# A change to a kernel

A Trainium2 kernel in raw Bass. Each change is traced through the code before it is run; then its result is given, and at the end why.

## The inputs

The reference program's inputs, by name, type and shape:

~~~text
x: float32 [6250, 256]
src: int32 [206250]
dst: int32 [206250]
L0_gnn_W: float32 [256, 256]
L0_gnn_att_src: float32 [4, 64]
L0_gnn_att_dst: float32 [4, 64]
L0_gnn_bias: float32 [256]
L0_ffn_ln_w: float32 [256]
L0_ffn_ln_b: float32 [256]
L0_ffn_W: float32 [256, 256]
L0_ffn_b: float32 [256]
~~~

## The kernel

This version passes the check below. Parts that the changes do not touch are left out, as marked.

~~~python
import itertools
import concourse.bass as bass
from concourse import mybir
from contextlib import ExitStack
F32 = mybir.dt.float32
I32 = mybir.dt.int32
I16 = mybir.dt.int16
U32 = mybir.dt.uint32
BF16 = mybir.dt.bfloat16
ALU = mybir.AluOpType
ACT = mybir.ActivationFunctionType
AX = mybir.AxisListType
N, C, H, HID = 6250, 256, 4, 64
E_IN = 206250
P = 128
NT = -(-N // P)
NODES = P * NT
FULL = N // NT
REST = N - FULL * NT
assert FULL == P - 1
HR = HID + 1
SUMS = H * HR
ROW = SUMS + H
# ... lines 24 to 26 left out
EPAD = P * CW
E_LAST = E_IN - (P - 1) * CW
assert 0 < E_LAST <= CW
R = 4
TURNS = STEPS // R
assert TURNS * R == STEPS
L = T + 1
FLY = 6
LATE = STEPS - 5
SB = 403
NSB = EPAD // SB
assert NSB * SB == EPAD and NSB == 4 * P and CW == 4 * SB
NS = NT + 1
BATCH = [0, 2, 5, *range(10, NS + 1, 5)]
assert BATCH[-1] == NS
RL = 14
QT = 7
NQ = NT // QT
assert NQ * QT == NT
NEG = -1.0e30
SLOPE = 0.2
EPS = 1e-5
PAD_DST = 8191
ITERS = 30
CH = 2
NC = -(-NT // CH)
# ... lines 53 to 58 stand in the diff
        self.eng, self.sem, self.base, self.n, self.reg = eng, sem, 0, 0, 0
    def add(self, ins):
        self.n += 1
        return ins.then_inc(self.sem, 1)
    def mark(self):
        return self.base + self.n
    def wait(self, mark=None):
        self.eng.wait_ge(self.sem, self.reg + (self.mark() if mark is None else mark))
def turns(eng, count, body, chain=None, written=1):
# ... lines 68 to 70 left out
    if written == count:
# ... lines 72 to 75 left out
    with eng.Fori(written, count) as i:
# ... lines 77 to 79 left out
    if chain:
        assert chain.n == per
        chain.base, chain.n, chain.reg = chain.base + per * (count - written), 0, 0
def back(i, u, lag, ring):
    turns_back = (max(lag - u, 0) + ring - 1) // ring
    if isinstance(i, int) and i < turns_back:
        return None
    return i - turns_back, u - lag + turns_back * ring
def schedule(stages, ring):
    def body(i):
        for u in range(ring):
            for stage, lag in stages:
                at = back(i, u, lag, ring)
                if at:
                    stage(*at)
# ... lines 95 to 98 left out
            if lag > extra:
                k = steps + extra - lag
                stage(k // ring, k % ring)
def part_tiles(b):
    return b * QT, (b + 1) * QT
def wait_count(eng, sem, count):
# ... lines 105 to 116 stand in the diff
def build(nc, x, src, dst, gW, att_src, att_dst, gbias, ln_w, ln_b, fW, fb, out):
    dram = dict(
        srcp=nc.dram_tensor("srcp", (EPAD,), U32).ap(),
        dstp=nc.dram_tensor("dstp", (NSB, SB), I16).ap(),
        haug=nc.dram_tensor("haug", (NODES, ROW), F32).ap(),
        adn=nc.dram_tensor("adn", (NODES, 2 * H), F32).ap(),
        adz=nc.dram_tensor("adz", (EPAD + NODES, H), F32).ap(),
        sums=nc.dram_tensor("sums", (EPAD + 1, ROW), F32).ap(),
    )
    with ExitStack() as ctx:
        sb = lambda name, shape, dt=F32: ctx.enter_context(nc.sbuf_tensor(name, shape, dt))
        sem = lambda name: ctx.enter_context(nc.semaphore(name))
        res = dict(
            ident=sb("ident", [P, P]),
            ones=sb("ones", [P, P]),
            X=sb("X", [P, NT, C]),
            half_neg=sb("half_neg", [P, NT]),
            bst=sb("bst", [P, NT, 6]),
            mv=sb("mv", [P, NT, 2]),
            ve=sb("ve", [P, NT]),
            rstd=sb("rstd", [P, NT]),
            nmr=sb("nmr", [P, NT]),
            adsum=sb("adsum", [P, NT, 2 * H]),
            eself=sb("eself", [P, NT, H]),
            end_idx=sb("end_idx", [P, NT], U32),
            e1_idx=sb("e1_idx", [P, 1], U32),
            maskneg=sb("maskneg", [P, P]),
            tail=sb("tail", [P, ROW]),
            WT=sb("WT", [P, 2, C]),
            b100=sb("b100", [P, C]),
        )
        *attend, s_merged = attention(nc, sem, res, dram, x, src, dst, gW, att_src, att_dst, gbias, ln_w, ln_b, fW, fb)
        iterate = scan_ffn(nc, sem, res, dram, out, s_merged)
        with nc.Block() as block:
            @block.sync
            def _(sp):
                attend[0](sp)
                iterate[0](sp)
# ... lines 155 to 170 left out
def attention(nc, sem, res, dram, x, src, dst, gW, att_src, att_dst, gbias, ln_w, ln_b, fW, fb):
    ident, ones, X, mv, rstd, ve = (res[n] for n in ("ident", "ones", "X", "mv", "rstd", "ve"))
    bst, half_neg, adsum, eself = (res[n] for n in ("bst", "half_neg", "adsum", "eself"))
    end_idx, e1_idx, maskneg, WT, b100 = (res[n] for n in ("end_idx", "e1_idx", "maskneg", "WT", "b100"))
    tail = res["tail"]
    srcp, dstp, haug, adn, adz, sums = (dram[n] for n in ("srcp", "dstp", "haug", "adn", "adz", "sums"))
    WID = ROW + 2 * H
    ZR = (EPAD + NODES) // P
    assert ZR * P == EPAD + NODES
    with ExitStack() as ctx:
        sb = lambda name, shape, dt=F32: ctx.enter_context(nc.sbuf_tensor(name, shape, dt))
# ... lines 182 to 200 left out
        part = sb("part", [P, 1])
# ... lines 202 to 218 left out
        where = sb("where", [P, 2, NT])
# ... lines 220 to 228 left out
        ends = [0, *itertools.accumulate((2 * C, 2 * WID, 2 * WID, 2 * C, 4 * C))]
# ... lines 230 to 258 left out
        psum = ctx.enter_context(nc.psum_tensor("psum", [P, 8 * 512], F32))
# ... lines 260 to 268 left out
        s_x = [sem(f"s_x{b}") for b in range(NQ)]
# ... lines 270 to 286 left out
        s_scat = [sem(f"s_scat{q}") for q in range(FLY)]
# ... lines 288 to 308 left out
        s_g = [sem(f"s_g{q}") for q in range(FLY)]
# ... lines 310 to 335 left out
        def gathered(eng, k):
            for q in range(FLY):
                eng.wait_ge(s_g[q], 16 * (((k + 1) * T - q + FLY - 1) // FLY))
        def sync_prepare(sp):
            sp.wait_ge(s_dpad, 1)
            for p0, p1 in ((0, 112), (112, P - 1)):
                sp.dma_start(D[p0:p1, :], dst[p0 * CW:p1 * CW].rearrange("(p c) -> p c", c=CW)).then_inc(s_d, 16)
            sp.dma_start(D[P - 1:P, 0:E_LAST], dst[(P - 1) * CW:E_IN].rearrange("(a c) -> a c", a=1)).then_inc(s_d, 16)
            sp.wait_ge(s_d16, 1)
            sp.dma_start(dstp.rearrange("(p b) c -> p (b c)", p=P), D16[:, :]).then_inc(s_dstp, 16)
# ... lines 346 to 352 stand in the diff
                sp.dma_start(adz.rearrange("(p c) h -> p (c h)", p=P)[:, q * ZR:(q + 1) * ZR],
                             raw[:, 0:ZR // 4 + 1, :].rearrange("p c h -> p (c h)")[:, 0:ZR]).then_inc(s_adz0, 16)
            sp.wait_ge(s_pads, 1)
            even = E_IN // P * P
            sp.dma_start(srcp[0:even].rearrange("(p c) -> p c", p=P), src[0:even].rearrange("(p c) -> p c", p=P)).then_inc(s_misc, 16)
            sp.dma_start(srcp[even:E_IN].rearrange("(a c) -> a c", a=1), src[even:E_IN].rearrange("(a c) -> a c", a=1)).then_inc(s_misc, 16)
            sp.dma_start(srcp[E_IN:EPAD].rearrange("(a c) -> a c", a=1), pads[:, :]).then_inc(s_misc, 16)
            sp.dma_start(sums[EPAD:EPAD + 1, :], nullrow[:, :]).then_inc(s_misc, 16)
            for b in range(NQ):
# ... lines 362 to 367 left out
        def load_idx(sp, k):
            u = k % R
            if k >= R:
                gathered(sp, k - R)
            sp.dma_start(idx[:, u, :], srcp.rearrange("(p c) -> p c", c=CW)[:, k * T:(k + 1) * T]).then_inc(s_idx[u], 16)
        def sync_attend(sp):
            for k in range(R, STEPS + R):
# ... lines 375 to 377 left out
                sp.dma_start(sums[0:EPAD, :].rearrange("(p c) f -> p c f", c=CW)[:, (k - R) * T:(k - R + 1) * T, :],
                             G[:, k % R, :, :]).then_inc(s_st[k % R], 16)
        def scalar_prepare(act):
# ... lines 381 to 387 left out
            with nc.allow_non_contiguous_dma(reason="a bias as a column"):
                act.dma_start(fbc[:, :], fb.rearrange("(k p) -> p k", p=P)).then_inc(s_wf, 16)
            def count_blocks(i):
                if i >= JB:
                    act.wait_ge(s_sign, i - JB + 1)
                nc.scalar.activation(junk1[:, i % JB, :], ps_last[:, :], ACT.Sign, bias=nid_half[:, i:i + 1], scale=-1.0,
                                     accum_out=sign1[:, i:i + 1]).then_inc(s_sign, 1)
            def copy_x(t):
# ... lines 396 to 398 left out
                nc.scalar.activation(xT[:, t % 2, :, :], ps_xt[t % 2][:, 0:C].rearrange("p (k n) -> p k n", k=2),
                                     ACT.Copy).then_inc(s_xtc, 1)
            def logits(t):
                act.wait_ge(s_h, t + 1)
                act.wait_ge(s_rstd, t + 1)
                nc.scalar.activation(adsum[:, t, :], ps_h[t % HB][:, ROW:WID], ACT.Copy, scale=rstd[:, t:t + 1]).then_inc(s_adsum, 1)
# ... lines 405 to 408 left out
            for i0, i1 in zip(BATCH, BATCH[1:]):
                for i in range(i0, i1):
                    count_blocks(i)
                act.wait_ge(s_sign, i1)
                nc.scalar.activation(cidx[:, i0:i1], sign1[:, i0:i1], ACT.Copy, scale=0.5, bias=NSB / 2).then_inc(s_cidx, 1)
# ... lines 414 to 418 left out
        def scalar_attend(act):
# ... lines 420 to 445 left out
            for h in range(H):
                wait_count(act, s_fill, h - 1)
                nc.scalar.activation(ps_fill[h % 2], raw[:, :, h], ACT.Copy).then_inc(s_head, 1)
# ... lines 449 to 459 left out
            nc.scalar.activation(tail[:, :], G[:, R - 1, T - 1, :], ACT.Copy).then_inc(s_tail, 1)
        def gpsimd_prepare(pool):
# ... lines 462 to 470 left out
            g.memset(X[96:P, REST:NT, :], 0.0).then_inc(s_xpad, 1)
# ... lines 472 to 474 left out
            ch.wait()
            g.memset(nullrow[:, SUMS:ROW], NEG).then_inc(s_pads, 1)
            ch.add(g.memset(half_neg[:, :], -0.5))
            def find_row(i):
# ... lines 479 to 484 left out
                pool.indirect_dma_start(out=LR[:, i % RL, :], out_offset=None, in_=dstp[:, :],
                                        in_offset=bass.IndirectOffsetOnAxis(ap=cidx[:, i:i + 1], axis=0),
                                        ).then_inc(s_lr[i % RL], 16)
            def root(b):
                t0, t1 = b * QT, (b + 1) * QT
                pool.wait_ge(s_stats, b + 1)
                ch.wait()
                g.tensor_tensor(rstd[:, t0:t1], ve[:, t0:t1], half_neg[:, t0:t1], ALU.pow).then_inc(s_rstd, QT)
# ... lines 493 to 499 left out
            for t in range(NT):
                pool.wait_ge(s_adsum, t + 1)
                wait_count(pool, s_scat[t % FLY], 16 * (t // FLY))
                pool.indirect_dma_start(out=adz[:, :], out_offset=bass.IndirectOffsetOnAxis(ap=begin_idx[:, t:t + 1], axis=0),
                                        in_=adsum[:, t, 0:H], in_offset=None).then_inc(s_scat[t % FLY], 16)
            pool.wait_ge(s_adn, 16)
            pool.indirect_dma_start(out=ad0[:, :], out_offset=None, in_=adn[:, :],
                                    in_offset=bass.IndirectOffsetOnAxis(ap=first_idx[:, 0:1], axis=0)).then_inc(s_ad0, 16)
        def gpsimd_attend(pool):
            pool.wait_ge(s_hst[0], 16 * ((NQ + 1) // 2))
            pool.wait_ge(s_hst[1], 16 * (NQ // 2))
            for k in range(STEPS):
# ... lines 512 to 516 left out
                for t in range(T):
                    n = k * T + t
                    wait_count(pool, s_g[n % FLY], 16 * (n // FLY))
                    pool.indirect_dma_start(
                        out=G[:, u, t, :], out_offset=None, in_=haug[:, :],
                        in_offset=bass.IndirectOffsetOnAxis(ap=idx[:, u, t:t + 1], axis=0),
                    ).then_inc(s_g[n % FLY], 16)
        def vector_prepare(dve):
# ... lines 525 to 538 left out
            ch.wait()
# ... lines 540 to 544 left out
            ch.wait()
# ... lines 546 to 555 left out
            ch.wait()
            for k in range(2):
                for a in range(2):
                    last = v.tensor_reduce(W2[:, k, SUMS + a * H:SUMS + (a + 1) * H],
                                           wprod[:, k, a, :].rearrange("p (h f) -> p h f", h=H),
                                           axis=AX.X, op=ALU.add)
# ... lines 562 to 567 left out
            ch.wait()
# ... lines 569 to 576 left out
            def stats(t):
                b = t // QT
                if t % QT == 0:
                    dve.wait_ge(s_x[b], 48 if t < REST else 32)
                ins = v.bn_stats(bst[:, t, :], X[:, t, :])
                if t % QT == QT - 1:
                    ch.add(ins)
                    ch.wait()
                    t0, t1 = b * QT, (b + 1) * QT
                    for t in range(t0, t1):
                        last = v.bn_aggr(mv[:, t, :], bst[:, t, :])
                    ch.add(last)
                    ch.wait()
                    v.tensor_scalar(ve[:, t0:t1], mv[:, t0:t1, 1], EPS, None, ALU.add).then_inc(s_stats, 1)
            def rows(t):
# ... lines 592 to 595 left out
                v.scalar_tensor_tensor(out=hrow[:, b % 2, t % QT, :], in0=ps_h[t % HB][:, 0:ROW], scalar=rstd[:, t:t + 1],
                                       in1=brow[:, :], op0=ALU.mult, op1=ALU.add).then_inc(s_hrow, 1)
# ... lines 598 to 605 left out
            for t in range(NT + LAG):
# ... lines 607 to 610 left out
                if t == NS - 1:
# ... lines 612 to 614 left out
                    ch.wait()
                    ch.add(v.tensor_scalar(begin[:, :], begin[:, :], SB * (NSB / 2.0), None, ALU.add))
                    ch.wait()
# ... lines 618 to 621 left out
                    ch.wait()
                    ch.add(v.tensor_tensor(where[:, :, :], where[:, :, :], some[:, :].unsqueeze(1).to_broadcast([P, 2, NT]), ALU.mult))
                    ch.wait()
# ... lines 625 to 627 left out
                    ch.wait()
                    v.tensor_copy(begin_idx[:, :], where[:, 0, :]).then_inc(s_begin, 1)
# ... lines 630 to 634 left out
            ch.wait()
            v.tensor_scalar(ZC[:, :], KEEP[:, :], -1.0, -NEG, ALU.add, ALU.mult).then_inc(s_init, 1)
            ch.add(v.scalar_tensor_tensor(out=e1[:, :], in0=part[:, :], scalar=float(CW), in1=e1[:, :],
                                          op0=ALU.mult, op1=ALU.add))
            ch.wait()
            v.tensor_scalar(e1_idx[:, :], e1[:, :], -1.0, None, ALU.add)
            ch.add(v.tensor_scalar(meq[:, :], ps_last[:, 3 * P:4 * P], first[:, :], None, ALU.is_equal))
            ch.wait()
            ch.add(v.tensor_tensor(meq[:, :], meq[:, :], tri[:, :], ALU.mult))
            ch.wait()
# ... lines 645 to 652 left out
            ch.wait()
            v.tensor_reduce(rowmean[:, :], fWr[:, :, :], axis=AX.X, op=ALU.add)
            ch.add(v.tensor_reduce(bcol[:, :], wprod[:, :, 0, :], axis=AX.X, op=ALU.add))
            ch.wait()
            v.tensor_scalar(rowmean[:, :], rowmean[:, :], 1.0 / C, None, ALU.mult)
            ch.add(v.tensor_tensor(bcol[:, :], bcol[:, :], fbc[:, :], ALU.add))
            ch.wait()
# ... lines 660 to 670 left out
            for h in range(H):
                dve.wait_ge(s_head, h + 1)
                v.tensor_tensor_scan(AD[:, h, :], KEEP[:, :], ps_fill[h % 2], 0.0, ALU.mult, ALU.add).then_inc(s_fill, 1)
        def vector_attend(dve):
            ch = Chain(dve, s_datt)
            v = nc.vector
            done = {"lz": 0, "msg": 0}
# ... lines 678 to 685 left out
            def logit_leaky(k):
                u = k % R
                ch.wait(done["z"])
# ... lines 689 to 691 left out
            def max_forward(k):
                u = k % R
                ch.wait(done["lz"])
# ... lines 695 to 698 left out
            def max_backward(k):
                u = k % R
                ch.wait(done["fw"])
# ... lines 702 to 705 left out
            def below_max(k):
                u = k % R
                ch.wait(max(done["bm"], done["msg"]))
                v.tensor_tensor(el[:, k % 2, :], lz[:, u, :], bm[:, u, :], ALU.subtract).then_inc(s_el, 1)
# ... lines 710 to 719 left out
            def carry_in(k):
                ch.wait(done["msg"])
# ... lines 722 to 728 left out
            def sums_of(k, h):
                if h == 0:
                    ch.wait(done["msg"])
                    wait_count(dve, s_rows, k - 1)
                v.tensor_tensor_scan(RS[:, k % 2, h, :, :].rearrange("p f t -> p (f t)"), keep[:, k % 2, :, :].rearrange("p f t -> p (f t)"),
                                     ps_m[:, h, :, :].rearrange("p f t -> p (f t)"), 0.0, ALU.mult, ALU.add).then_inc(s_sums, 1)
            for k in range(STEPS):
                logit_sum(k)
                sums = 0 < k <= LATE
# ... lines 738 to 748 left out
        def tensor_prepare(pe):
# ... lines 750 to 757 left out
            def transposes(t):
                if t % QT == 0:
                    pe.wait_ge(s_x[t // QT], 48 if t < REST else 32)
# ... lines 761 to 788 left out
        def gpsimd_fix(pool):
            for u in range(R):
                pool.wait_ge(s_st[u], TURNS * 16)
            pool.indirect_dma_start(out=last_row, out_offset=None, in_=sums[:, :],
                                    in_offset=bass.IndirectOffsetOnAxis(ap=e1_idx[:, 0:1], axis=0)).then_inc(s_e1, 16)
            pool.wait_ge(s_fixed, 1)
            pool.indirect_dma_start(out=sums[:, :], out_offset=bass.IndirectOffsetOnAxis(ap=e1_idx[:, 0:1], axis=0),
                                    in_=fixed, in_offset=None).then_inc(s_merged, 16)
        def scalar_fix(act):
# ... lines 798 to 800 left out
            nc.scalar.activation(twT.rearrange("p h q -> p (h q)"), ps_twT, ACT.Copy).then_inc(s_twc, 1)
# ... lines 802 to 815 left out
        def vector_fix(dve):
            ch = Chain(dve, s_dfix)
            v = nc.vector
            heads = lambda ap: ap[:, 0:SUMS].rearrange("p (h f) -> p h f", h=H)
# ... lines 820 to 826 left out
            ch.wait()
            v.tensor_reduce(tmax, tm, axis=AX.X, op=ALU.max).then_inc(s_tmax, 1)
            dve.wait_ge(s_tmax, 1)
            v.tensor_tensor(tm, tm, tmax.unsqueeze(2).to_broadcast([P, H, P]), ALU.subtract).then_inc(s_tlog, 1)
            dve.wait_ge(s_e1, 16)
            ch.add(v.tensor_tensor(emax, tmax, last_row[:, SUMS:ROW], ALU.max))
            ch.wait()
            v.tensor_tensor(ediff[:, 0, :], last_row[:, SUMS:ROW], emax, ALU.subtract)
            v.tensor_tensor(ediff[:, 1, :], tmax, emax, ALU.subtract).then_inc(s_ediff, 1)
            v.tensor_copy(fixed[:, SUMS:ROW], emax)
            dve.wait_ge(s_escale, 1)
            v.tensor_tensor(heads(fixed), heads(last_row), escale[:, 0, :].unsqueeze(2).to_broadcast([P, H, HR]), ALU.mult)
            dve.wait_ge(s_tsum, 1)
            ch.add(v.tensor_tensor(heads(earlier), heads(ps_tsum), escale[:, 1, :].unsqueeze(2).to_broadcast([P, H, HR]), ALU.mult))
            ch.wait()
            v.tensor_tensor(fixed[:, 0:SUMS], fixed[:, 0:SUMS], earlier[:, 0:SUMS], ALU.add).then_inc(s_fixed, 1)
        def sync(sp):
            sync_prepare(sp)
            with nc.allow_non_contiguous_dma(reason="a step's indices of each partition"):
                for k in range(R):
                    load_idx(sp, k)
                for q in range(FLY):
                    sp.wait_ge(s_scat[q], 16 * ((NT - q + FLY - 1) // FLY))
# ... lines 850 to 867 left out
        return sync, gpsimd, scalar, vector, tensor, s_merged
def scan_ffn(nc, sem, res, dram, out, s_merged):
    ident, mv, rstd, nmr, ve, bst, half_neg = (res[n] for n in ("ident", "mv", "rstd", "nmr", "ve", "bst", "half_neg"))
    X, WT, b100, eself, end_idx = (res[n] for n in ("X", "WT", "b100", "eself", "end_idx"))
    haug, sums = dram["haug"], dram["sums"]
# ... lines 873 to 885 stand in the diff
        den = sb("den", [P, 2, QT, H])
        part = sb("partw", [P, 2, 2, QT, H])
        cst = sb("cst", [P, U, CH, 6])
# ... lines 889 to 900 stand in the diff
        s_S = [sem(f"s_S{q}") for q in range(FLY)]
        s_below = sem("s_below")
# ... lines 903 to 908 stand in the diff
        s_x1var = sem("s_x1var")
        s_x1root = sem("s_x1root")
        s_norm = sem("s_norm")
        s_aff = sem("s_aff")
        s_tanh = sem("s_tanh")
# ... lines 914 to 917 left out
        s_xp = sem("s_xp")
        s_h2T = sem("s_h2T")
        s_prod = sem("s_prod")
        s_dffn = sem("s_dffn")
        s_bn = sem("s_bn")
# ... lines 923 to 957 stand in the diff
        def gpsimd(pool):
# ... lines 959 to 994 stand in the diff
                g.tensor_tensor(r100[:, u, 0:w], cve[:, u, 0:w], half_neg[:, 0:w], ALU.pow).then_inc(s_r, 1)
            iterate(pool, turn)
            for q in range(ALL - 3, ALL):
                root(q, q % U, tiles(LAST, q - (ALL - U)))
        def scalar(act):
# ... lines 1000 to 1027 stand in the diff
                wait_count(act, s_ve, q + 1 - U)
                nc.scalar.activation(h2[:, u, 0:w * C], h1[:, u, 0:w * C], ACT.Silu, scale=1.0 / HS).then_inc(s_silu, 1)
            def copy_t(q, u, w):
# ... lines 1031 to 1064 stand in the diff
        def vector(dve):
            dve.wait_ge(s_merged, 16)
            ch = Chain(dve, s_dffn)
# ... lines 1068 to 1085 stand in the diff
                ch.add(v.reciprocal(den[:, i, :, :], den[:, i, :, :]))
                ch.wait()
                v.tensor_tensor(part[:, i, :, :, :], share[:, i, :, :, :],
# ... lines 1089 to 1123 stand in the diff
                    last = v.bn_stats(cst[:, u, a, :], h2[:, u, a * C:(a + 1) * C])
                last.then_inc(s_bn, 1)
            def moments(q, u, w):
                dve.wait_ge(s_bn, 2 * q + 1)
                dve.nop(nofuse=True)
                for a in range(w):
                    last = v.bn_aggr(cmv[:, u, a, :], cst[:, u, a, :])
                last.then_inc(s_bn, 1)
            def variance(q, u, w):
                dve.wait_ge(s_bn, 2 * q + 2)
                wait_count(dve, s_r, q + 1 - U)
                v.tensor_scalar(cve[:, u, 0:w], cmv[:, u, 0:w, 1], EPS, 1.0 / (HS * HS), ALU.add, ALU.mult).then_inc(s_ve, 1)
            def affine(q, j, u, a, w):
                if a == 0:
                    dve.wait_ge(s_prod, q + 1)
# ... lines 1139 to 1158 stand in the diff
                    if u < lead:
                        moments(*ahead)
# ... lines 1161 to 1201 stand in the diff
                    last = nc.tensor.transpose(ps_x[XB[u]][:, n * P:(n + 1) * P], h2[:, u, n * P:(n + 1) * P], ident[:, :])
# ... lines 1203 to 1209 stand in the diff
                    for k in range(2):
                        last = nc.tensor.matmul(ps_g[u][:, a * C:(a + 1) * C], h2T[:, u, (a * 2 + k) * P:(a * 2 + k + 1) * P],
                                                WT[:, k, :], start=(k == 0), stop=(k == 1))
                last.then_inc(s_prod, 1)
            def turn(q0, j0, where):
                for u in range(U):
                    q = q0 + u
                    transposes(q, u, tiles(where, u))
                    if not (isinstance(q, int) and q < 2):
                        product(q - 2, (u - 2) % U, tiles(where, u - 2))
            iterate(pe, turn)
            for q in range(ALL - 2, ALL):
                product(q, q % U, tiles(LAST, q - (ALL - U)))
        return sync, gpsimd, scalar, vector, tensor
def kernel(x, src, dst, L0_gnn_W, L0_gnn_att_src, L0_gnn_att_dst, L0_gnn_bias,
# ... lines 1225 to 1237 left out
    out = nc.dram_tensor("out", (N, C), F32, kind="ExternalOutput").ap()
    build(nc, *args, out)
    return run_bass_kernel_spmd(nc, [arrays], core_ids=[0]).results[0]["out"]
~~~

## The check

Each version is built for the chip and then run in the instruction-level simulator with its race detector on. The run must end, and the outputs must be finite and agree with the reference within bounds. A version can fail by a data race, a semaphore race, a deadlock, NaN or inf, wrong values, a read of memory that it has not written, or a refusal by the build. The simulator fills memory that was never written with NaN and refuses most reads of bytes that still belong to an earlier tile.

## Change 1, to the kernel above

~~~diff
--- before.py
+++ after.py
@@ -53,6 +53,21 @@
 SHORT = NT - (NC - 1) * CH
 U = 5
 assert NC % U == 0 and CH == 2 and SHORT == 1
+NA = 2 * U
+NB = NC - NA
+ALL_A = ITERS * NA
+ALL = ITERS * NC
+AHEAD_PARTS = 3
+OWN_ACT = 4
+def begins(b):
+    return 12 + 55 * (b - AHEAD_PARTS)
+FETCH, BELOW, SHARE, NORM, SCALE, OWN, ADD, MEAN, ROOT, READY = 0, 46, 54, 55, 56, 63, 64, 92, 100, 104
+def due(q, what, every, count):
+    for b in range(AHEAD_PARTS, NQ):
+        i = q - begins(b) - what
+        if 0 <= i < every * count and i % every == 0:
+            return b, i // every
+    return None
 HS = 100.0
 class Chain:
     def __init__(self, eng, sem):
@@ -105,12 +120,11 @@
     if isinstance(count, int) and count <= 0:
         return
     eng.wait_ge(sem, count)
-def node_rows(ap, b):
-    t0, t1 = b * QT, (b + 1) * QT
+def node_rows(ap, t0, t1):
     pieces = []
     for p0, p1 in ((0, FULL // 16 * 16), (FULL // 16 * 16, FULL)):
         pieces.append((p0, p1, t0, t1, ap[p0 * NT:p1 * NT, :].rearrange("(p i) c -> p i c", i=NT)[:, t0:t1, :]))
-    n = min(max(REST - t0, 0), QT)
+    n = min(max(REST - t0, 0), t1 - t0)
     if n:
         pieces.append((FULL, P, t0, t0 + n, ap[FULL * NT + t0:FULL * NT + t0 + n, :].rearrange("(a i) c -> a i c", a=1)))
     return pieces
@@ -346,7 +360,7 @@
             for b in range(NQ):
                 if b == REST // QT:
                     sp.wait_ge(s_xpad, 1)
-                for p0, p1, t0, t1, rows in node_rows(x, b):
+                for p0, p1, t0, t1, rows in node_rows(x, *part_tiles(b)):
                     sp.dma_start(X[p0:p1, t0:t1, :], rows).then_inc(s_x[b], 16)
             sp.wait_ge(s_zero, 1)
             for q in range(4):
@@ -873,13 +887,9 @@
     with ExitStack() as ctx:
         sb = lambda name, shape, dt=F32: ctx.enter_context(nc.sbuf_tensor(name, shape, dt))
         Hs = sb("Hs", [P, NT, C])
-        OW = 3
-        own = sb("own", [P, OW, QT, ROW])
-        S = sb("S", [P, NT, ROW])
-        FB = U * CH * C
-        assert 4 * FB <= NT * ROW
-        ffn_buffers = S[:, :, :].rearrange("p t f -> p (t f)")[:, 0:4 * FB].rearrange("p (n u c) -> p n u c", n=4, u=U)
-        th, h1, h2, h2T = (ffn_buffers[:, n, :, :] for n in range(4))
+        own = sb("own", [P, 2, QT, ROW])
+        S = sb("S", [P, 2, QT, ROW])
+        th, h1, h2, h2T = (sb(n, [P, U, CH * C]) for n in ("th", "h1", "h2", "h2T"))
         nmax = sb("nmax", [P, 2, QT, H])
         below = sb("below", [P, 2, 2, QT, H])
         share = sb("share", [P, 2, 2, QT, H])
@@ -889,12 +899,12 @@
         cmv = sb("cmv", [P, U, CH, 2])
         cve = sb("cve", [P, U, CH])
         r100 = sb("r100", [P, U, CH])
+        nmean = sb("nmean", [P, NT])
         psum = ctx.enter_context(nc.psum_tensor("ps", [P, 8 * 512], F32))
-        assert QT * C <= 4 * 512 and NQ % 2 and U == 5
-        ps_sum = [psum[:, n * 2048:n * 2048 + QT * C] for n in range(2)]
+        assert QT * C <= 4 * 512 and U == 5
+        ps_sum = [psum[:, n * 2048:n * 2048 + QT * C] for n in (1, 0)]
         ps_g = [psum[:, n * 512:(n + 1) * 512] for n in (0, 1, 2, 3, 7)]
         ps_x = [psum[:, n * 512:(n + 1) * 512] for n in (4, 5, 6)]
-        nmean = sb("nmean", [P, NT])
         XB = [0, 1, 2, 0, 1]
         XD = [2, 2, 5, 3, 3]
         s_own = [sem(f"s_own{b}") for b in range(NQ)]
@@ -903,6 +913,8 @@
         s_share = sem("s_share")
         s_part = sem("s_part")
         s_ownw = sem("s_ownw")
+        s_ownt = sem("s_ownt")
+        s_taken = sem("s_taken")
         s_scaled = sem("s_scaled")
         s_agg = sem("s_agg")
         s_added = sem("s_added")
@@ -923,35 +935,37 @@
         s_pffn = sem("s_pffn")
         s_fin = sem("s_fin")
         s_out = sem("s_out")
-        TURNS_F = NC // U
-        ALL = ITERS * NC
+        FIRST, MID, LAST = 0, 1, 2
+        OUT = [0, 5, 10, 15, 20, 23, NC]
         def chunk_rows(ap, j, w):
-            return ap[:, bass.ds(j * CH, w), :].rearrange("p a c -> p (a c)")
-        FIRST, MID, LAST = 0, 1, 2
+            return ap[:, j * CH:j * CH + w, :].rearrange("p a c -> p (a c)")
         def tiles(where, u):
             return SHORT if (where == LAST and u == U - 1) or (where == FIRST and u == -1) else CH
         def iterate(eng, turn):
-            turn(0, 0, FIRST)
-            turn(U, U, MID)
-            with eng.Fori(2, TURNS_F - 1) as b:
-                turn(b * U, b * U, MID)
-            turn(NC - U, NC - U, LAST)
+            for q in range(0, ALL_A, U):
+                turn(q, q % NA, MID)
+            turn(ALL_A, NA, MID)
+            for j in range(NA + U, NC - U, U):
+                turn(ALL_A + j - NA, j, MID)
+            turn(ALL_A + NB - U, NC - U, LAST)
             with eng.Fori(1, ITERS) as it:
-                turn(it * NC, 0, FIRST)
-                with eng.Fori(1, TURNS_F - 1) as b:
-                    turn(it * NC + b * U, b * U, MID)
-                turn(it * NC + (NC - U), NC - U, LAST)
+                turn(it * NB + ALL_A, NA, FIRST)
+                for j in range(NA + U, NC - U, U):
+                    turn(it * NB + (ALL_A + j - NA), j, MID)
+                turn(it * NB + (ALL_A + NB - U), NC - U, LAST)
         def sync(sp):
             sp.wait_ge(s_merged, 16)
             for b in range(NQ):
-                if b >= OW:
-                    sp.wait_ge(s_agg, b - OW + 1)
-                sp.dma_start(own[:, b % OW, :, :],
+                if b in (2, 3):
+                    sp.wait_ge(s_agg, b - 1)
+                if b >= 4:
+                    sp.wait_ge(s_taken, b - 3)
+                sp.dma_start(own[:, b % 2, :, :],
                              haug.rearrange("(p i) c -> p i c", i=NT)[:, b * QT:(b + 1) * QT, :]).then_inc(s_own[b], 16)
             parts = 0
-            for b in range(NQ):
-                sp.wait_ge(s_fin, b + 1)
-                for p0, p1, t0, t1, rows in node_rows(out, b):
+            for j0, j1 in zip(OUT, OUT[1:]):
+                sp.wait_ge(s_fin, j1)
+                for p0, p1, t0, t1, rows in node_rows(out, j0 * CH, min(j1 * CH, NT)):
                     sp.dma_start(rows, X[p0:p1, t0:t1, :]).then_inc(s_out, 16)
                     parts += 1
             sp.wait_ge(s_out, 16 * parts)
@@ -959,36 +973,43 @@
             pool.wait_ge(s_merged, 16)
             ch = Chain(pool, s_pffn)
             g = nc.gpsimd
-            def ends(b):
-                for t in range(b * QT, (b + 1) * QT):
-                    wait_count(pool, s_S[t % FLY], 16 * (t // FLY))
-                    pool.indirect_dma_start(out=S[:, t, :], out_offset=None, in_=sums[:, :],
-                                            in_offset=bass.IndirectOffsetOnAxis(ap=end_idx[:, t:t + 1], axis=0),
-                                            ).then_inc(s_S[t % FLY], 16)
+            def end_row(b, i):
+                t = b * QT + i
+                wait_count(pool, s_S[t % FLY], 16 * (t // FLY))
+                if i == 0 and b >= 2:
+                    pool.wait_ge(s_scaled, b - 1)
+                pool.indirect_dma_start(out=S[:, b % 2, i, :], out_offset=None, in_=sums[:, :],
+                                        in_offset=bass.IndirectOffsetOnAxis(ap=end_idx[:, t:t + 1], axis=0),
+                                        ).then_inc(s_S[t % FLY], 16)
             def roots(b):
                 t0, t1 = part_tiles(b)
                 pool.wait_ge(s_x1var, b + 1)
                 ch.add(g.tensor_tensor(rstd[:, t0:t1], ve[:, t0:t1], half_neg[:, t0:t1], ALU.pow))
                 ch.wait()
                 g.tensor_tensor(nmr[:, t0:t1], rstd[:, t0:t1], nmean[:, t0:t1], ALU.mult).then_inc(s_x1root, 1)
-            for b in range(NQ):
-                ends(b)
-                if b >= 3:
-                    roots(b - 3)
-            for b in range(NQ - 3, NQ - 1):
-                roots(b)
+            def later_part(q):
+                if due(q, FETCH, 6, QT):
+                    end_row(*due(q, FETCH, 6, QT))
+                if due(q, ROOT, 1, 1):
+                    roots(due(q, ROOT, 1, 1)[0])
+            for b in range(AHEAD_PARTS):
+                for i in range(QT):
+                    end_row(b, i)
+            roots(0)
             def turn(q0, j0, where):
                 for u in range(U):
                     q = q0 + u
                     w = tiles(where, u)
+                    if isinstance(q, int):
+                        if q in (3, 7):
+                            roots((q + 1) // 4)
+                        later_part(q)
                     pool.wait_ge(s_tanh, q + 1)
                     wait_count(pool, s_silu, q + 1 - U)
                     pool.nop(nofuse=True)
                     g.tensor_tensor(h1[:, u, 0:w * C], chunk_rows(Hs, j0 + u, w), th[:, u, 0:w * C], ALU.add).then_inc(s_add, 1)
                     if not (isinstance(q, int) and q < 3):
                         root(q - 3, (u - 3) % U, tiles(where, u - 3))
-                if isinstance(q0, int) and q0 == 0:
-                    roots(NQ - 1)
             def root(q, u, w):
                 pool.wait_ge(s_ve, q + 1)
                 wait_count(pool, s_aff, q + 1 - U)
@@ -1000,28 +1021,37 @@
             def shares(b):
                 act.wait_ge(s_below, b + 1)
                 nc.scalar.activation(share[:, b % 2, :, :, :], below[:, b % 2, :, :, :], ACT.Exp).then_inc(s_share, 1)
-            def own_part(b):
-                act.wait_ge(s_own[b], 16)
-                act.wait_ge(s_part, b + 1)
-                for j in range(QT):
-                    for h in range(H):
-                        o = own[:, b % OW, j, h * HR:h * HR + HID]
-                        last = nc.scalar.activation(o, o, ACT.Copy,
-                                                    scale=part[:, b % 2, 1, j, h:h + 1])
+            def own_tile(b, i):
+                if i == 0:
+                    act.wait_ge(s_own[b], 16)
+                    act.wait_ge(s_part, b + 1)
+                for h in range(H):
+                    o = own[:, b % 2, i, h * HR:h * HR + HID]
+                    last = nc.scalar.activation(o, o, ACT.Copy, scale=part[:, b % 2, 1, i, h:h + 1])
+                return last
+            def normalise(b, i):
+                t = b * QT + i
+                if i == 0:
+                    act.wait_ge(s_x1root, b + 1)
+                last = nc.scalar.activation(Hs[:, t, :], X[:, t, :], ACT.Identity,
+                                            scale=rstd[:, t:t + 1], bias=nmr[:, t:t + 1])
+                if t % CH or t == NT - 1:
+                    last.then_inc(s_norm, 1)
+            def later_part(q):
+                if due(q, SHARE, 1, 1):
+                    shares(due(q, SHARE, 1, 1)[0])
+                if due(q, OWN, 4, QT):
+                    own_tile(*due(q, OWN, 4, QT)).then_inc(s_ownt, 1)
+                if due(q, READY, 2, QT):
+                    normalise(*due(q, READY, 2, QT))
+            for b in range(2):
+                shares(b)
+                for i in range(OWN_ACT):
+                    last = own_tile(b, i)
                 last.then_inc(s_ownw, 1)
-            def normalise(b):
-                t0, t1 = part_tiles(b)
-                act.wait_ge(s_x1root, b + 1)
-                for t in range(t0, t1):
-                    last = nc.scalar.activation(Hs[:, t, :], X[:, t, :], ACT.Identity,
-                                                scale=rstd[:, t:t + 1], bias=nmr[:, t:t + 1])
-                    if t % CH or t == NT - 1:
-                        last.then_inc(s_norm, 1)
-            for b in range(NQ):
-                shares(b)
-                own_part(b)
-                if b >= 2:
-                    normalise(b - 2)
+            shares(2)
+            for i in range(QT):
+                normalise(0, i)
             def silu(q, u, w):
                 act.wait_ge(s_add, q + 1)
                 wait_count(act, s_xp, q + 1 - U)
@@ -1031,34 +1061,28 @@
                 act.wait_ge(s_xp, q + 1)
                 wait_count(act, s_prod, q + 1 - U)
                 nc.scalar.activation(h2T[:, u, 0:w * C], ps_x[XB[u]][:, 0:w * C], ACT.Copy).then_inc(s_h2T, 1)
-            def turn(q0, j0, where, sem, done):
+            def turn(q0, j0, where):
                 for u in range(U):
                     q = q0 + u
+                    j = j0 + u
                     w = tiles(where, u)
-                    act.wait_ge(sem, done(q))
+                    if isinstance(q, int):
+                        if q in (3, 7):
+                            for i in range(QT):
+                                normalise((q + 1) // 4, i)
+                        later_part(q)
+                    if isinstance(q, int) and (q < NA or ALL_A <= q < ALL_A + NB):
+                        act.wait_ge(s_norm, j + 1)
+                    else:
+                        act.wait_ge(s_aff, q + (1 - (NA if j < NA else NB)))
                     wait_count(act, s_add, q + 1 - U)
                     act.nop(nofuse=True)
-                    nc.scalar.activation(th[:, u, 0:w * C], chunk_rows(Hs, j0 + u, w), ACT.Tanh, scale=1.0 / HS).then_inc(s_tanh, 1)
+                    nc.scalar.activation(th[:, u, 0:w * C], chunk_rows(Hs, j, w), ACT.Tanh, scale=1.0 / HS).then_inc(s_tanh, 1)
                     if not (isinstance(q, int) and q < 1):
                         silu(q - 1, (u - 1) % U, tiles(where, u - 1))
                     if not (isinstance(q, int) and q < 3):
                         copy_t(q - 3, (u - 3) % U, tiles(where, u - 3))
-            def first_turn(q0, j0, where):
-                turn(q0, j0, where, s_norm, lambda q: q + 1)
-            def later_turn(q0, j0, where):
-                turn(q0, j0, where, s_aff, lambda q: q + (1 - NC))
-            first_turn(0, 0, FIRST)
-            normalise(NQ - 2)
-            first_turn(U, U, MID)
-            normalise(NQ - 1)
-            with act.Fori(2, TURNS_F - 1) as b:
-                first_turn(b * U, b * U, MID)
-            first_turn(NC - U, NC - U, LAST)
-            with act.Fori(1, ITERS) as it:
-                later_turn(it * NC, 0, FIRST)
-                with act.Fori(1, TURNS_F - 1) as b:
-                    later_turn(it * NC + b * U, b * U, MID)
-                later_turn(it * NC + (NC - U), NC - U, LAST)
+            iterate(act, turn)
             silu(ALL - 1, (ALL - 1) % U, SHORT)
             for q in range(ALL - 3, ALL):
                 copy_t(q, q % U, tiles(LAST, q - (ALL - U)))
@@ -1068,18 +1092,18 @@
             v = nc.vector
             ch.add(v.memset(cve[:, :, :], 0.0))
             def shares(b):
-                t0, t1 = b * QT, (b + 1) * QT
+                t0, t1 = part_tiles(b)
                 i = b % 2
                 for q in range(FLY):
                     dve.wait_ge(s_S[q], 16 * ((t1 - q + FLY - 1) // FLY))
-                ch.add(v.tensor_tensor(nmax[:, i, :, :], S[:, t0:t1, SUMS:ROW], eself[:, t0:t1, :], ALU.max))
+                ch.add(v.tensor_tensor(nmax[:, i, :, :], S[:, i, :, SUMS:ROW], eself[:, t0:t1, :], ALU.max))
                 ch.wait()
-                v.tensor_tensor(below[:, i, 0, :, :], S[:, t0:t1, SUMS:ROW], nmax[:, i, :, :], ALU.subtract)
+                v.tensor_tensor(below[:, i, 0, :, :], S[:, i, :, SUMS:ROW], nmax[:, i, :, :], ALU.subtract)
                 v.tensor_tensor(below[:, i, 1, :, :], eself[:, t0:t1, :], nmax[:, i, :, :], ALU.subtract).then_inc(s_below, 1)
             def norms(b):
                 i = b % 2
                 dve.wait_ge(s_share, b + 1)
-                ch.add(v.tensor_tensor(den[:, i, :, :], S[:, b * QT:(b + 1) * QT, HID:SUMS:HR], share[:, i, 0, :, :], ALU.mult))
+                ch.add(v.tensor_tensor(den[:, i, :, :], S[:, i, :, HID:SUMS:HR], share[:, i, 0, :, :], ALU.mult))
                 ch.wait()
                 ch.add(v.tensor_tensor(den[:, i, :, :], den[:, i, :, :], share[:, i, 1, :, :], ALU.add))
                 ch.wait()
@@ -1089,35 +1113,91 @@
                                 den[:, i, :, :].unsqueeze(1).to_broadcast([P, 2, QT, H]), ALU.mult).then_inc(s_part, 1)
             def tile_heads(ap, width):
                 return ap[:, :, 0:H * width].rearrange("p t (h f) -> p t h f", h=H)[:, :, :, 0:HID]
-            def gathered(b):
-                hs = tile_heads(Hs[:, b * QT:(b + 1) * QT, :], HID)
-                dve.wait_ge(s_part, b + 1)
-                v.tensor_tensor(hs, tile_heads(S[:, b * QT:(b + 1) * QT, :], HR),
-                                part[:, b % 2, 0, :, :].unsqueeze(3).to_broadcast([P, QT, H, HID]),
-                                ALU.mult).then_inc(s_scaled, 1)
-            def added(b):
+            def weighted(to, rows, b, a, i0, i1):
+                return v.tensor_tensor(tile_heads(to, HID if a == 0 else HR), tile_heads(rows, HR),
+                                       part[:, b % 2, a, i0:i1, :].unsqueeze(3).to_broadcast([P, i1 - i0, H, HID]), ALU.mult)
+            def gathered(b, i0, i1):
+                return weighted(Hs[:, b * QT + i0:b * QT + i1, :], S[:, b % 2, i0:i1, :], b, 0, i0, i1)
+            def own_rows(b, i0, i1):
+                o = own[:, b % 2, i0:i1, :]
+                return weighted(o, o, b, 1, i0, i1)
+            def own_added(b, i0, i1):
+                hs = tile_heads(Hs[:, b * QT + i0:b * QT + i1, :], HID)
+                return v.tensor_tensor(hs, hs, tile_heads(own[:, b % 2, i0:i1, :], HR), ALU.add)
+            def added(b, i0, i1, agg):
+                xs = X[:, b * QT + i0:b * QT + i1, :].rearrange("p t c -> p (t c)")
+                return v.scalar_tensor_tensor(out=xs, in0=agg, scalar=0.0, in1=xs, op0=ALU.max, op1=ALU.add)
+            def spread(b, i):
+                return v.bn_stats(bst[:, b * QT + i, :], X[:, b * QT + i, :])
+            def means(b):
                 t0, t1 = part_tiles(b)
-                xs = X[:, t0:t1, :].rearrange("p t c -> p (t c)")
-                dve.wait_ge(s_agg, b + 1)
-                v.scalar_tensor_tensor(out=xs, in0=ps_sum[b % 2], scalar=0.0, in1=xs, op0=ALU.max, op1=ALU.add).then_inc(s_added, 1)
-                dve.wait_ge(s_added, b + 1)
-                for t in range(t0, t1):
-                    last = v.bn_stats(bst[:, t, :], X[:, t, :])
-                ch.add(last)
-                ch.wait()
                 for t in range(t0, t1):
                     last = v.bn_aggr(mv[:, t, :], bst[:, t, :])
                 ch.add(last)
                 ch.wait()
                 v.tensor_scalar(nmean[:, t0:t1], mv[:, t0:t1, 0], -1.0, None, ALU.mult)
                 v.tensor_scalar(ve[:, t0:t1], mv[:, t0:t1, 1], EPS, 1.0 / (HS * HS), ALU.add, ALU.mult).then_inc(s_x1var, 1)
-            for b in range(NQ):
-                shares(b)
-                norms(b)
-                gathered(b)
-                if b:
-                    added(b - 1)
-            added(NQ - 1)
+            def all_added(b, agg):
+                ins = added(b, 0, QT, agg)
+                if b < 2:
+                    ins.then_inc(s_added, 1)
+                    dve.wait_ge(s_added, b + 1)
+                else:
+                    ch.add(ins)
+                    ch.wait()
+                for i in range(QT):
+                    last = spread(b, i)
+                ch.add(last)
+                ch.wait()
+                means(b)
+            def hs_rows(b, i0, i1):
+                return Hs[:, b * QT + i0:b * QT + i1, :].rearrange("p t c -> p (t c)")
+            at = {}
+            def later_part(q):
+                if due(q, BELOW, 1, 1):
+                    shares(due(q, BELOW, 1, 1)[0])
+                if due(q, NORM, 1, 1):
+                    norms(due(q, NORM, 1, 1)[0])
+                if due(q, SCALE, 4, QT):
+                    b, i = due(q, SCALE, 4, QT)
+                    if i == 0:
+                        dve.wait_ge(s_part, b + 1)
+                    ins = gathered(b, i, i + 1)
+                    if i == QT - 1:
+                        ins.then_inc(s_scaled, 1)
+                    else:
+                        ch.add(ins)
+                        at[b, "scaled"] = ch.mark()
+                if due(q, ADD, 4, QT):
+                    b, i = due(q, ADD, 4, QT)
+                    if i < QT - 1:
+                        ch.wait(at[b, "scaled"])
+                    else:
+                        dve.wait_ge(s_scaled, b + 1)
+                    dve.wait_ge(s_ownt, (b - AHEAD_PARTS) * QT + i + 1)
+                    ins = own_added(b, i, i + 1)
+                    if i == QT - 1:
+                        ins.then_inc(s_taken, 1)
+                    else:
+                        ch.add(ins)
+                        at[b, "own"] = ch.mark()
+                if due(q, ADD + 1, 4, QT):
+                    b, i = due(q, ADD + 1, 4, QT)
+                    if i < QT - 1:
+                        ch.wait(at[b, "own"])
+                    else:
+                        dve.wait_ge(s_taken, b - 1)
+                    ch.add(added(b, i, i + 1, hs_rows(b, i, i + 1)))
+                    at[b, "added"] = ch.mark()
+                if due(q, ADD + 2, 4, QT):
+                    b, i = due(q, ADD + 2, 4, QT)
+                    ch.wait(at[b, "added"])
+                    ch.add(spread(b, i))
+                    at[b, "spread"] = ch.mark()
+                if due(q, MEAN, 1, 1):
+                    b = due(q, MEAN, 1, 1)[0]
+                    ch.wait(at[b, "spread"])
+                    means(b)
             def stats(q, u, w):
                 dve.wait_ge(s_silu, q + 1)
                 for a in range(w):
@@ -1139,20 +1219,59 @@
                     dve.wait_ge(s_r, q + 1)
                 if a >= w:
                     return
-                ins = v.scalar_tensor_tensor(out=Hs[:, bass.ds(j * CH + a, 1), :].rearrange("p a c -> p (a c)"),
-                                             in0=ps_g[u][:, a * C:(a + 1) * C],
+                ins = v.scalar_tensor_tensor(out=Hs[:, j * CH + a, :], in0=ps_g[u][:, a * C:(a + 1) * C],
                                              scalar=r100[:, u, a:a + 1], in1=b100[:, :], op0=ALU.mult, op1=ALU.add)
                 if a == w - 1:
                     ins.then_inc(s_aff, 1)
+            def final(j):
+                w = SHORT if j == NC - 1 else CH
+                dve.wait_ge(s_aff, ALL_A if j < NA else ALL - NC + j + 1)
+                v.scalar_tensor_tensor(out=chunk_rows(X, j, w), in0=chunk_rows(Hs, j, w), scalar=1.0 / HS,
+                                       in1=chunk_rows(X, j, w), op0=ALU.mult, op1=ALU.add).then_inc(s_fin, 1)
+            def parts_ahead():
+                shares(0)
+                norms(0)
+                dve.wait_ge(s_part, 1)
+                ch.add(gathered(0, 0, QT))
+                dve.wait_ge(s_own[0], 16)
+                own_rows(0, OWN_ACT, QT).then_inc(s_scaled, 1)
+                shares(1)
+                norms(1)
+                dve.wait_ge(s_part, 2)
+                ch.add(gathered(1, 0, QT))
+                dve.wait_ge(s_own[1], 16)
+                own_rows(1, OWN_ACT, QT).then_inc(s_scaled, 1)
+                dve.wait_ge(s_agg, 1)
+                all_added(0, ps_sum[0])
+                shares(2)
+                dve.wait_ge(s_agg, 2)
+                all_added(1, ps_sum[1])
             AHEAD = 3
-            for q in range(AHEAD):
-                stats(q, q, CH)
-                moments(q, q, CH)
-                variance(q, q, CH)
-            def turn(q0, j0, where, lead=U):
+            parts_ahead()
+            norms(2)
+            dve.wait_ge(s_part, 3)
+            stats(0, 0, CH)
+            ch.add(gathered(2, 0, QT))
+            dve.wait_ge(s_own[2], 16)
+            moments(0, 0, CH)
+            own_rows(2, 0, QT).then_inc(s_scaled, 1)
+            variance(0, 0, CH)
+            stats(1, 1, CH)
+            dve.wait_ge(s_scaled, 3)
+            own_added(2, 0, QT).then_inc(s_taken, 1)
+            moments(1, 1, CH)
+            dve.wait_ge(s_taken, 1)
+            variance(1, 1, CH)
+            stats(2, 2, CH)
+            all_added(2, hs_rows(2, 0, QT))
+            moments(2, 2, CH)
+            variance(2, 2, CH)
+            def turn(q0, j0, where, lead=U, done=None):
                 for u in range(U):
                     w = tiles(where, u)
                     ahead = (q0 + (u + AHEAD), (u + AHEAD) % U, tiles(where, u + AHEAD))
+                    if isinstance(q0, int):
+                        later_part(q0 + u)
                     if u < lead:
                         stats(*ahead)
                     affine(q0 + u, j0 + u, u, 0, w)
@@ -1161,41 +1280,40 @@
                     affine(q0 + u, j0 + u, u, 1, w)
                     if u < lead:
                         variance(*ahead)
-            turn(0, 0, FIRST)
-            with dve.Fori(1, TURNS_F - 1) as b:
-                turn(b * U, b * U, MID)
-            turn(NC - U, NC - U, LAST)
+                    if done:
+                        for j in done(u):
+                            final(j)
+            for q in range(0, ALL_A, U):
+                turn(q, q % NA, MID)
+            turn(ALL_A, NA, MID, done=lambda u: range(0, 0))
+            turn(ALL_A + U, NA + U, MID, done=lambda u: (u,))
+            turn(ALL_A + 2 * U, NC - U, LAST, done=lambda u: (U + u,))
             with dve.Fori(1, ITERS - 1) as it:
-                turn(it * NC, 0, FIRST)
-                with dve.Fori(1, TURNS_F - 1) as b:
-                    turn(it * NC + b * U, b * U, MID)
-                turn(it * NC + (NC - U), NC - U, LAST)
-            turn(ALL - NC, 0, FIRST)
-            with dve.Fori(1, TURNS_F - 1) as b:
-                turn(b * U + (ITERS - 1) * NC, b * U, MID)
-            turn(ALL - U, NC - U, LAST, lead=U - AHEAD)
-            dve.wait_ge(s_aff, ALL)
-            for b in range(NQ):
-                xs = X[:, b * QT:(b + 1) * QT, :].rearrange("p t c -> p (t c)")
-                hs = Hs[:, b * QT:(b + 1) * QT, :].rearrange("p t c -> p (t c)")
-                v.scalar_tensor_tensor(out=xs, in0=hs, scalar=1.0 / HS, in1=xs, op0=ALU.mult, op1=ALU.add).then_inc(s_fin, 1)
+                turn(it * NB + ALL_A, NA, FIRST)
+                turn(it * NB + (ALL_A + U), NA + U, MID)
+                turn(it * NB + (ALL_A + 2 * U), NC - U, LAST)
+            turn(ALL - NB, NA, FIRST)
+            turn(ALL - NB + U, NA + U, MID, done=lambda u: (NA + u,))
+            turn(ALL - U, NC - U, LAST, lead=U - AHEAD,
+                 done=lambda u: (NA + U + u,) if u < 2 else (NA + U + u, NC - U + u - 2))
+            final(NC - 2)
+            final(NC - 1)
         def tensor(pe):
             def heads(ap, width):
                 return ap[:, 0:H * width].rearrange("p (h f) -> p h f", h=H)[:, :, 0:HID]
             def add_own(b):
                 pe.wait_ge(s_scaled, b + 1)
                 pe.wait_ge(s_ownw, b + 1)
-                wait_count(pe, s_added, b - 1)
                 for j in range(QT):
-                    to = heads(ps_sum[b % 2][:, j * C:(j + 1) * C], HID)
+                    to = heads(ps_sum[b][:, j * C:(j + 1) * C], HID)
                     nc.tensor.matmul(to, ident[:, :], heads(Hs[:, b * QT + j, :], HID), start=True, stop=False)
-                    last = nc.tensor.matmul(to, ident[:, :], heads(own[:, b % OW, j, :], HR), start=False, stop=True)
+                    last = nc.tensor.matmul(to, ident[:, :], heads(own[:, b % 2, j, :], HR), start=False, stop=True)
                 last.then_inc(s_agg, 1)
-            for b in range(NQ):
-                add_own(b)
+            add_own(0)
+            add_own(1)
             def transposes(q, u, w):
                 if isinstance(q, int) and q == 0:
-                    pe.wait_ge(s_added, NQ - 1)
+                    pe.wait_ge(s_added, 1)
                 pe.wait_ge(s_silu, q + 1)
                 wait_count(pe, s_h2T, q + 1 - XD[u])
                 for n in range(w * 2):
@@ -1203,7 +1321,7 @@
                 last.then_inc(s_xp, 1)
             def product(q, u, w):
                 if isinstance(q, int) and q == 0:
-                    pe.wait_ge(s_added, NQ)
+                    pe.wait_ge(s_added, 2)
                 pe.wait_ge(s_h2T, q + 1)
                 wait_count(pe, s_aff, q + 1 - U)
                 for a in range(w):
~~~

### Trace

1. The hunks in order.
   - Constants: NA=10, NB=15, ALL_A=300, ALL=750, and the `due` timetable.
   - `node_rows` takes tile bounds.
   - Buffers: `own` and `S` shrink to two slots; `th, h1, h2, h2T` get their own tensors; `ps_sum` swaps halves; `s_ownt` and `s_taken` are new.
   - `iterate` first runs chunks 0..9 thirty times, then chunks 10..24 thirty times.
   - Sync: new waits on `own`; output in groups `OUT`.
   - Pool: `end_row` and `roots` spread over the steps.
   - Scalar: `own_tile` and `normalise` spread over the steps.
   - Vector: parts 0..2 ahead, parts 3..6 interleaved, and `final(j)` placed among the turns.
   - Tensor: `add_own` for parts 0 and 1 only.

2. Space. ROW is 264. Before, `own` took 22,176 bytes and `S` 51,744. Now `own` and `S` take 14,784 each, and the four FFN tensors 4·5·512·4 = 40,960. That is 70,528 against 73,920, so the sum shrinks.

3. PSUM. `ps_sum[0]` covers banks 4 to 7 and `ps_sum[1]` banks 0 to 3. Could a transpose into banks 4, 5, 6 meet the read of part 0? The first waits `pe.wait_ge(s_added, 1)`, which is incremented by the read itself. Products use banks 0 to 3 and 7 after `pe.wait_ge(s_added, 2)`, and part 1 is read by then. The Trainium skill's PSUM page makes two engines on one bank and quadrant an error; these waits keep them apart.

4. Start-up deadlock? Vector's `stats(2)` needs `s_silu` 3, which scalar gives at q=3 after `normalise(1)`. That needs `s_x1root` 2, from pool's `roots(1)`, which needs `s_x1var` 2 from `all_added(1, ps_sum[1])`, issued before `stats(2)`. At q=7, `roots(2)` needs `s_x1var` 3, issued before the vector turns. `s_own[2]` needs `s_agg` 1, already met. No cycle.

5. Slots of `S` and `own`. Part 2 overwrites `S` slot 0 after `s_scaled` 1, whose increment sits on `own_rows(0, ...)`, behind `gathered(0)` in vector's strict FIFO. Part 5 waits for 4, given by part 3's last `gathered` at q=12+56+24=92, while its fetch starts at 122. For `own`, b=4, 5, 6 wait `s_taken` 1, 2, 3, given by the last `own_added` of parts 2, 3, 4. These are the slots' previous users.

6. The timetable for part 3 (begins 12). Fetches run at 12 to 48, `shares` at 58, Exp at 66, `norms` at 67, scaling at 68 to 92, scalar's own rows at 75 to 99, adds at 76 to 100, means at 104, roots at 112, normalise at 116 to 128. Scalar at step 75 waits for vector's step 67. Vector's steps up to 66 need silu of chunk 69 at most, issued by scalar at step 70, so scalar's block is released. The adds wait `s_ownt` (b-3)·7+i+1, matching the increments. Part 6 normalises last at 177+104+12=293, before 300.

7. Loop counts. `s_norm` reaches 3, 7, 10 after parts 0, 1, 2, enough for chunks 0..9; part 3 lifts it to 11 at tile 21, which completes chunk 10. In phase B chunk 10 at q=315 waits `s_aff` 301, its own last update. The ragged tile is chunk 24 only: `LAST` at u=4 and `FIRST` at u=-1 give width 1.

8. `final(j)` waits. For j<10 it waits `s_aff` 300; for j=10 it waits 750-25+11=736, the increment for q=735; for j=24 it waits 750. Each reads a finished `Hs` chunk.

9. The order of `s_fin`. Turn 305 gives chunks 0..4, turn 310 gives 5..9, turn 740 gives 10..14: fifteen increments in chunk order. Turn 745 uses `(NA + U + u,) if u < 2 else (NA + U + u, NC - U + u - 2)`.
   - u=0: 15 (16th). u=1: 16 (17th).
   - u=2: 17 (18th), then 20 (19th).
   - u=3: 18 (20th), then 21 (21st).
   - u=4: 19 (22nd), then 22 (23rd).
   - After the loop: 23 (24th) and 24 (25th).

10. Does sync's `sp.wait_ge(s_fin, j1)` fit that order? `OUT` is 0, 5, 10, 15, 20, 23, 25.
   - At 5, 10 and 15 the counts match the chunks.
   - For the group 15..20 the wait is 20. The 20th increment belongs to chunk 18, while chunk 19 comes 22nd.
   - That group stores `X[p0:p1, t0:t1, :]` for tiles 30 to 39, and chunk 19 is tiles 38 and 39.
   - At 23, chunks 0 to 22 are all done, so that wait fits. At 25 everything is done.

11. Could another line hold the store back until chunk 19? Between the waits, sync only issues DMAs and waits on `s_fin`; `s_out` is awaited after all stores are issued. On vector, `final(19)` comes at u=4, after `affine` of q=749, and its own wait is `s_aff` 745, already met. Nothing makes it wait for the store either. So a DMA from SP reads `X` tiles 38 and 39 while VectorE updates them in place, with no edge either way. The Trainium skill treats engines as independent processors, with unsynchronised access to the same memory a hazard.

12. Weighing. The mismatched group is present on every schedule, as the increments have a fixed order on one engine. Stale X would give finite wrong values for some rows if the store read early, but the race detector should name the unordered pair regardless of values. The remaining handshakes closed. The forecast is a data race on `X` between the output DMA for chunks 15..19 and `final(19)`.

Verdict before the run: it fails with a data race (chance of passing: 4 in 100).

### Result

The version failed with a data race.

~~~text
RaceCondition: Single-core race (core 0)
READ(X) without proper synchronization with prior op WRITE(X) which is DVE instruction #7958, but this READ is only synchronized with DVE instructions through #7955. The current op is SDMA packets on HWDGE queue of SP (qSPDynamicHW) engines 0,1,2,3,4,5,6,7,8,9,10,11,12,13,14,15 (#303 on engine 0).
Prior Instruction I-27876 : DVE TensorScalarPtr wait:S[s_aff]>=745 out=[dt.float32@X_set+9728:[[12544, 128], [1, 512]]] in=[dt.float32@Hs_set+9728:[[12544, 128], [1, 512]], 0.01, dt.float32@X_set+9728:[[12544, 128], [1, 512]]] op0=AluOpType.mult reverse0=False op1=AluOpType.add reverse1=False apply_transpose=False is_tensor_scalar_addr=False is_scalar_tensor_tensor=True is_tensor_tensor_scan=False negate_second_output=False  update:S[s_fin]++1
Current Instruction I-1229 :  SP DMACopy wait:S[s_fin]>=20 out=[dt.float32@out_set+7680:[[12544, 112], [1, 2560]]] in=[dt.float32@X_set+7680:[[12544, 112], [1, 2560]]] queue=qSPDynamicHW mode=Copy oob_is_err=True cce_op=AluOpType.bypass single_packet=False ant_dge_precooked=True  update:S[s_out]+=16
~~~

## Trying a fix

Step 10 found this. The load wait is SP's `s_fin` >= 20, reading `X_set+7680` for 2560 elements, while DVE #7958 writes `X_set+9728`, chunk 19 (19·512). The repair makes `s_fin` increments follow chunk order, which keeps the groups of `OUT`; no other printed turn departs from it.

~~~diff
--- before.py
+++ after.py
@@ -1296,5 +1296,5 @@
             turn(ALL - NB + U, NA + U, MID, done=lambda u: (NA + u,))
             turn(ALL - U, NC - U, LAST, lead=U - AHEAD,
-                 done=lambda u: (NA + U + u,) if u < 2 else (NA + U + u, NC - U + u - 2))
+                 done=lambda u: (NA + U + u,) if u < 2 else (NA + U + 2 * u - 2, NA + U + 2 * u - 1))
             final(NC - 2)
             final(NC - 1)
~~~

The last turn now finishes chunks 15; 16; 17, 18; 19, 20; 21, 22, and then 23 and 24, so the count j1 means chunks 0 to j1-1 everywhere. Chunks 20, 21 and 22 wait for `s_aff` 746, 747 and 748, issued at u=0, 1 and 2, before their `final` calls at u=3, 4 and 4, so no deadlock arises. Counts and space stay unchanged. The remaining risk is wrong values or a later fault hidden by the abort. Chance of passing: 90 in 100.

The patched version passed the check.

The run confirms that the stores and the `final` updates are now ordered and that no later fault was hidden; the patched version was not run on a chip. The patch cures the fault and keeps every `OUT` group; it moves `final(18)` and `final(19)` one step earlier and `final(20)` and `final(21)` one step later. A wait of 22 for the group 15..20 was another place to mend. "The load wait" is false: that DMA stores `X` to `out`.

## Why change 1 failed

The rule that decides comes from the code: `s_fin` is one count, so a wait for j1 covers a chunk only if its increment is among the first j1. Before the change, one loop over `b` issued the updates and their increments in part order, and sync waited for b + 1 before it stored part b, so count and place agreed.

On a chip, the overview page calls engines independent and unsynchronised access a real hazard, so the store could send stale `X`; not run.

The trace in hindsight. The forecast was right, and for the right cause. Steps 9 to 11 decided it and hold: step 9 listed the increments, step 10 matched them to the wait, and step 11 looked for any other edge. The failing run bears out step 11, as no other line ordered the store, and the patched version passed once the increments followed chunk order.

To carry over. When a consumer's wait on one counter stands for "items 0 to n-1 are done" and a change spreads the producers over several turns, list the increments in issue order and check that the first n belong to exactly those items at every group boundary.
